# A change to a kernel

A Trainium2 kernel in Tile for eight cores. Each change is traced through the code before it is run; then its result is given, and at the end why.

## The inputs

From the reference program:

~~~python
kernel_name = 'mk_seq_preln_d1_jaxref_r4_00af31'
~~~

The reference program's inputs, by name, type and shape, before any split over the cores:

~~~text
L0_attn_x: bfloat16 [4, 2048, 256]
L0_attn_Wq: bfloat16 [256, 256]
L0_attn_bq: bfloat16 [256]
L0_attn_Wk: bfloat16 [256, 256]
L0_attn_bk: bfloat16 [256]
L0_attn_Wv: bfloat16 [256, 256]
L0_attn_bv: bfloat16 [256]
L0_attn_Wo: bfloat16 [256, 256]
L0_attn_bo: bfloat16 [256]
L0_ffn_W_r: bfloat16 [256, 256]
L0_ffn_W_k: bfloat16 [256, 256]
L0_ffn_W_v: bfloat16 [256, 256]
L0_ffn_mu_r: bfloat16 [256]
L0_ffn_mu_k: bfloat16 [256]
~~~

## The kernel

This version passes the check below.

~~~python
import contextlib
import numpy as np
import concourse.bass as bass
from concourse import mybir
from concourse.masks import make_identity
F32 = mybir.dt.float32
BF16 = mybir.dt.bfloat16
ACT = mybir.ActivationFunctionType
ALU = mybir.AluOpType
AX = mybir.AxisListType
E = 256
H = 16
N = 2048
NQ = 128
NT = 8
NB = 16
HORDER = (0, 2, 4, 6, 1, 3, 5, 7, 8, 10, 12, 14, 9, 11, 13, 15)
STAND_IN = 52.0
def input_shard_spec():
    return {"L0_attn_x": (("core_a", "core_b"), None, None)}
def kernel(tc, ins, outs):
    nc = tc.nc
    x = ins["L0_attn_x"]
    out = outs[0]
    pid = nc.sync.partition_id()
    half = nc.sync.snap(pid % 2)
    own = nc.sync.snap((pid % 2) * 1024)
    pe_half = nc.tensor.snap((nc.tensor.partition_id() % 2) * 128)
    halo = nc.sync.snap(2047 - (pid % 2) * 1024)
    with contextlib.ExitStack() as st:
        cst = st.enter_context(tc.tile_pool(name="cst", bufs=1))
        wk = st.enter_context(tc.tile_pool(name="wk", bufs=2))
        ps_s = st.enter_context(tc.psum_pool(name="ps_s", bufs=2))
        ps_a = st.enter_context(tc.psum_pool(name="ps_a", bufs=1))
        ps_m = st.enter_context(tc.psum_pool(name="ps_m", bufs=1))
        nc.scalar.preload_act_table(ACT.Exp)
        x_sb = cst.tile([128, NB, E], BF16, name="x_sb")
        xq = cst.tile([128, NT, E], BF16, name="xq")
        wnat = {}
        for w in ("L0_attn_Wk", "L0_attn_Wq", "L0_attn_Wv", "L0_attn_Wo", "L0_ffn_W_r", "L0_ffn_W_k", "L0_ffn_W_v"):
            wnat[w] = cst.tile([128, 2, E], BF16, name="n_" + w)
        def load_w(eng, w):
            eng.dma_start(out=wnat[w][:], in_=ins[w][:, :].rearrange("(o p) f -> p o f", p=128))
        xv = x[0, :, :].rearrange("(h b p) f -> p b h f", h=2, p=128)
        def load_x(b0):
            nc.sync.dma_start(out=x_sb[:, b0:b0 + 2, :], in_=xv[:, b0 // 2, :, :])
        def load_xh(b0, nb, h):
            nc.sync.dma_start(out=x_sb[:, b0:b0 + nb, :].rearrange("p (b h) f -> p b h f", h=2)[:, :, h, :],
                              in_=xv[:, b0 // 2:(b0 + nb) // 2, h, :])
        ident = cst.tile([128, 128], BF16, name="ident")
        make_identity(nc, ident[:])
        zt = cst.tile([128, 512], BF16, name="zt")
        nc.vector.memset(zt[:], 0.0)
        load_x(0)
        load_x(2)
        load_w(nc.scalar, "L0_attn_Wk")
        load_w(nc.scalar, "L0_attn_Wq")
        cols = cst.tile([128, 3, 2], BF16, name="cols")
        def load_col(k, vn):
            nc.gpsimd.dma_start(out=cols[:, k, :], in_=ins[vn][:].rearrange("(c p) -> p c", p=128),
                                allow_slow_non_contiguous=True)
        mhalf = cst.tile([128, 4], F32, name="mhalf")
        nc.gpsimd.memset(mhalf[:], -0.5)
        v_aug = cst.tile([128, NB, H, 17], BF16, name="v_aug")
        nc.gpsimd.memset(v_aug[:, :, :, 16:17], 1.0)
        load_col(0, "L0_attn_bq")
        chan = np.arange(128)
        par = (chan // 16) % 2
        hm = np.zeros((128, 8), np.float32)
        hm[chan, chan // 16] = 1.0
        ptab = nc.inline_tensor(np.concatenate([np.stack([1 - par, par], 1), hm], 1).astype(np.float32),
                                name="ptab")
        pm = cst.tile([128, 10], F32, name="pm")
        hmask = pm[:, 2:10]
        load_x(4)
        load_x(6)
        nc.sync.dma_start(out=pm[:], in_=ptab[:, :])
        load_w(nc.scalar, "L0_attn_Wv")
        bv_bc = cst.tile([128, E], BF16, name="bv_bc")
        bo_bc = cst.tile([128, E], BF16, name="bo_bc")
        nc.sync.dma_start(out=bv_bc[:], in_=ins["L0_attn_bv"][:].partition_broadcast(128))
        load_xh(8, 8, 0)
        load_xh(8, 8, 1)
        nc.sync.dma_start(out=xq[:], in_=x[0, bass.ds(own, 1024), :].rearrange("(b p) f -> p b f", p=128))
        hx = cst.tile([1, E], BF16, name="hx")
        nc.sync.dma_start(out=hx[:], in_=x[0, bass.ds(halo, 1), :])
        for w in ("L0_attn_Wo", "L0_ffn_W_r", "L0_ffn_W_k", "L0_ffn_W_v"):
            load_w(nc.sync, w)
        nc.sync.dma_start(out=bo_bc[:], in_=ins["L0_attn_bo"][:].partition_broadcast(128))
        table = nc.inline_tensor(np.array([[0.0], [1.0]], np.float32), name="half_table")
        halff = cst.tile([1, 1], F32, name="halff")
        nc.sync.dma_start(out=halff[:], in_=table[bass.ds(half, 1), :])
        wq = cst.tile([128, 2, 2, 2, 128], BF16, name="wq")
        nc.vector.memset(wq[:], 0.0)
        ones = cst.tile([128, 1], BF16, name="ones")
        rec_all = cst.tile([128, NT, H], F32, name="rec_all")
        rec_h = cst.tile([H, 1], F32, name="rec_h")
        yT = cst.tile([128, 2, NT * NQ + 1], BF16, name="yT")
        NP = 4
        pbuf = [cst.tile([128, 3 * 512], BF16, name=f"pbuf{i}") for i in range(NP)]
        bias_q = cst.tile([128, 2, 2], F32, name="bias_q")
        mu = cst.tile([128, 2, 2], F32, name="mu")
        mu1 = cst.tile([128, 2, 2], F32, name="mu1")
        xb = cst.tile([128, NT, E], F32, name="xb")
        wkT = cst.tile([128, 2, E], BF16, name="wkT")
        wvT = cst.tile([128, 2, E], BF16, name="wvT")
        woT = cst.tile([128, 2, E], BF16, name="woT")
        wrA = cst.tile([128, 2, E], BF16, name="wrA")
        wrB = cst.tile([128, 2, E], BF16, name="wrB")
        wkA = cst.tile([128, 2, E], BF16, name="wkA")
        wkB = cst.tile([128, 2, E], BF16, name="wkB")
        wv2 = cst.tile([128, 2, E], BF16, name="wv2")
        def wt_psum(w, bank):
            for ih in range(2):
                for oh in range(2):
                    nc.tensor.transpose(bank[:, ih * 256 + oh * 128: ih * 256 + oh * 128 + 128],
                                        wnat[w][:, oh, ih * 128:(ih + 1) * 128], ident[:])
            return bank[:, 0:512].rearrange("p (i o) -> p i o", i=2)
        def mbank(dt):
            n = 512 if dt == F32 else 1024
            return ps_m.tile([128, n], dt, name="m", tag="m")
        def warm(dst, k):
            for _ in range(k):
                nc.tensor.matmul(dst, lhsT=zt[:, 0:128], rhs=zt[:, 0:dst.shape[-1]], start=True, stop=True)
        def bn(src, npart=128, cnt=[0]):
            cnt[0] += 1
            bs = wk.tile([128, 6], F32, name="bs", tag="bs", bufs=8)
            nc.vector.bn_stats(out=bs[:npart], in_=src)
            return bs
        def rstd(var, n, npart, rs):
            ve = wk.tile([128, 4], F32, name="ve", tag="ve", bufs=4)
            nc.vector.tensor_scalar(out=ve[:npart, :n], in0=var, scalar1=1e-5, scalar2=None, op0=ALU.add)
            nc.gpsimd.tensor_tensor(out=rs, in0=ve[:npart, :n], in1=mhalf[:npart, :n], op=ALU.pow)
        def ln_apply(dst, src, mean, rs):
            nc.vector.tensor_scalar(out=dst, in0=src, scalar1=mean, scalar2=rs, op0=ALU.subtract, op1=ALU.mult)
        kT = cst.tile([128, 2, N], BF16, name="kT")
        qT = cst.tile([128, 2, 2, NT * NQ], BF16, name="qT")
        xnT = cst.tile([128, 2, N], BF16, name="xnT")
        xn_all = cst.tile([128, NB, E], BF16, name="xn_all")
        mv_all = cst.tile([128, NB, 2], F32, name="mv_all")
        rs_all = cst.tile([128, NB], F32, name="rs_all")
        nmr = cst.tile([128, NB], F32, name="nmr")
        bst = {}
        def stats(b):
            bst[b] = bn(x_sb[:, b, :])
        def aggr(b):
            nc.vector.bn_aggr(out=mv_all[:, b, :], in_=bst[b][:])
        def blk_rstd(b0, n):
            rstd(mv_all[:, b0:b0 + n, 1], n, 128, rs_all[:, b0:b0 + n])
        def v_apply(b):
            ln_apply(xn_all[:, b, :], x_sb[:, b, :], mv_all[:, b, 0:1], rs_all[:, b:b + 1])
        def blk_nmr(b0, n):
            sl = slice(b0, b0 + n)
            nc.vector.scalar_tensor_tensor(out=nmr[:, sl], in0=mv_all[:, sl, 0], scalar=-1.0, in1=rs_all[:, sl],
                                           op0=ALU.mult, op1=ALU.mult)
        def p_apply(b):
            nc.gpsimd.tensor_scalar(out=xn_all[:, b, :], in0=x_sb[:, b, :], scalar1=rs_all[:, b:b + 1],
                                    scalar2=nmr[:, b:b + 1], op0=ALU.mult, op1=ALU.add)
        def blk_tr(b0, n, bank, eng="dve"):
            for b in range(n):
                for i in range(2):
                    nc.tensor.transpose(bank[:, i * n * 128 + b * 128: i * n * 128 + b * 128 + 128],
                                        xn_all[:, b0 + b, i * 128:(i + 1) * 128], ident[:])
            dst = xnT[:, :, b0 * 128:(b0 + n) * 128]
            src = bank[:, 0:2 * n * 128].rearrange("p (i c) -> p i c", i=2)
            if eng == "act":
                nc.scalar.copy(dst, src)
            else:
                nc.vector.tensor_copy(dst, src)
        def half_k(G, b0, n, bank, eng="dve"):
            nc_ = n * 128
            for i in range(2):
                nc.tensor.matmul(bank[:, 0:nc_], lhsT=wkT[:, i, G * 128:(G + 1) * 128],
                                 rhs=xnT[:, i, b0 * 128:b0 * 128 + nc_], start=(i == 0), stop=(i == 1))
            dst = kT[:, G, b0 * 128:b0 * 128 + nc_]
            if eng == "act":
                nc.scalar.copy(dst, bank[:, 0:nc_])
            elif eng == "both":
                nc.scalar.copy(dst[:, 0:nc_ // 2], bank[:, 0:nc_ // 2])
                nc.vector.tensor_copy(dst[:, nc_ // 2:], bank[:, nc_ // 2:nc_])
            else:
                nc.vector.tensor_copy(dst, bank[:, 0:nc_])
        def quad_k(qd, G, bank):
            half_k(G, 4 * qd, 4, bank)
        def pair_v(kb, bank):
            for u in range(2):
                for i in range(2):
                    nc.tensor.matmul(bank[:, u * 256:(u + 1) * 256],
                                     lhsT=xnT[:, i, (kb + u) * 128:(kb + u + 1) * 128],
                                     rhs=wvT[:, i, :], start=(i == 0), stop=(i == 1))
            nc.vector.tensor_tensor(
                out=v_aug[:, kb:kb + 2, :, 0:16],
                in0=bank[:, 0:512].rearrange("p (u h d) -> p u h d", u=2, h=H),
                in1=bv_bc[:, :].rearrange("p (h d) -> p h d", h=H).unsqueeze(1).to_broadcast([128, 2, H, 16]),
                op=ALU.add)
        def q_mm(t, e, G, dst):
            for i in range(2):
                nc.tensor.matmul(dst, lhsT=wq[:, i, e, G, :], rhs=xnT[:, i, bass.ds(pe_half + 2 * t * NQ, NQ)],
                                 start=(i == 0), stop=(i == 1))
        def q_proj(t, e, bq):
            for G in range(2):
                q_mm(t, e, G, bq[:, G * NQ:(G + 1) * NQ])
            nc.vector.tensor_tensor(
                out=qT[:, e, :, t * NQ:(t + 1) * NQ], in0=bq[:, 0:2 * NQ].rearrange("p (g c) -> p g c", g=2),
                in1=bias_q[:, e, :].unsqueeze(2).to_broadcast([128, 2, NQ]), op=ALU.add)
        units = [(t, kq, h) for t in range(NT) for kq in range(4) for h in HORDER]
        chunks = [units[i:i + 3] for i in range(0, len(units), 3)]
        NC = len(chunks)
        acc = {}
        stile = {}
        def emit_s(n):
            ch = chunks[n]
            s = stile[n] = ps_s.tile([128, 3, 512], F32, name="s", tag="s")
            for i in range(4):
                for u, (t, kq, h) in enumerate(ch):
                    G, j, e = h // 8, (h % 8) // 2, h % 2
                    kb = 4 * kq + i
                    nc.tensor.matmul(s[:, u, i * NQ:(i + 1) * NQ],
                                     lhsT=kT[32 * j:32 * j + 32, G, kb * 128:(kb + 1) * 128],
                                     rhs=qT[32 * j:32 * j + 32, e, G, t * NQ:(t + 1) * NQ],
                                     start=True, stop=True)
        def emit_exp(n):
            p_ = pbuf[n % NP]
            nu = len(chunks[n])
            nc.scalar.activation(out=p_[:, 0:nu * 512], in_=stile[n][:, 0:nu, :].rearrange("p u c -> p (u c)"),
                                 func=ACT.Exp, bias=-STAND_IN)
        def emit_pv(n, extra):
            p_ = pbuf[n % NP]
            done = []
            for u, (t, kq, h) in enumerate(chunks[n]):
                first = kq == 0 and h == HORDER[0]
                last = kq == 3 and h == HORDER[-1]
                if first:
                    acc[t] = ps_a.tile([128, 512], F32, name="acc", tag="acc")
                for i in range(4):
                    o = (u * 4 + i) * NQ
                    nc.tensor.matmul(acc[t][:, h * 17:(h + 1) * 17], lhsT=p_[:, o:o + 128],
                                     rhs=v_aug[:, 4 * kq + i, h, :], start=first and i == 0, stop=last and i == 3,
                                     skip_group_check=True)
                if kq == 3 and h == HORDER[7]:
                    normalise(t, 0)
                if last:
                    normalise(t, 1)
                    done.append(t)
            if not done:
                for _ in range(extra):
                    nc.tensor.matmul(acc[t][:, 272:512], lhsT=zt[:, 0:128], rhs=zt[:, 0:240], start=False, stop=False,
                                     skip_group_check=True)
            return done
        hs_ = {}
        def normalise(t, G):
            a3 = acc[t][:, 136 * G:136 * G + 136].rearrange("p (h c) -> p h c", h=8)
            rec = rec_all[:, t, 8 * G:8 * G + 8]
            nc.vector.reciprocal(rec, a3[:, :, 16])
            hs = hs_[t, G] = wk.tile([128, 128], BF16, name=f"hs{G}", tag=f"hs{G}")
            nc.vector.tensor_tensor(out=hs[:].rearrange("p (h d) -> p h d", h=8), in0=a3[:, :, 0:16],
                                    in1=rec.unsqueeze(2).to_broadcast([128, 8, 16]), op=ALU.mult)
        def post(t):
            T = {}
            c0 = t * NQ + 1
            def s1(bt=None):
                bt = bt or mbank(BF16)
                hT = T["hT"] = wk.tile([128, 2, NQ], BF16, name="hT", tag="hT")
                for i in range(2):
                    nc.tensor.transpose(bt[:, i * 128:i * 128 + NQ], hs_[t, i][:], ident[:])
                nc.vector.tensor_copy(hT[:], bt[:, 0:256].rearrange("p (i c) -> p i c", i=2))
            def s2():
                bo, hT = mbank(F32), T["hT"]
                for i in range(2):
                    nc.tensor.matmul(bo[:, 0:256], lhsT=hT[:, i, :], rhs=woT[:, i, :], start=(i == 0), stop=(i == 1))
                x1 = T["x1"] = wk.tile([128, E], F32, name="x1", tag="x1", bufs=3)
                nc.vector.tensor_tensor(out=x1[:], in0=bo[:, 0:256], in1=xb[:, t, :], op=ALU.add)
                bs = bn(x1[:])
                mv = T["mv"] = wk.tile([128, 2], F32, name="mv2", tag="mv2")
                rs = T["rs"] = wk.tile([128, 1], F32, name="rs2", tag="rs2")
                nc.vector.bn_aggr(out=mv[:], in_=bs[:])
                rstd(mv[:, 1:2], 1, 128, rs[:])
            def s3():
                y = T["y"] = wk.tile([128, E], BF16, name="y", tag="y")
                ln_apply(y[:], T["x1"][:], T["mv"][:, 0:1], T["rs"][:, 0:1])
            def s4():
                bt, y = mbank(BF16), T["y"]
                for i in range(2):
                    nc.tensor.transpose(bt[:, i * 128:i * 128 + NQ], y[:, i * 128:(i + 1) * 128], ident[:])
                nc.vector.tensor_copy(yT[:, :, c0:c0 + NQ], bt[:, 0:256].rearrange("p (i c) -> p i c", i=2))
            def s5(o):
                bk = mbank(F32)
                for q, (wA, sh) in enumerate(((wkB, 0), (wkA, 1))):
                    for i in range(2):
                        nc.tensor.matmul(bk[:, 0:NQ], lhsT=wA[:, i, o * 128:(o + 1) * 128],
                                         rhs=yT[:, i, c0 - 1 + sh:c0 - 1 + sh + NQ],
                                         start=(q == 0 and i == 0), stop=(q == 1 and i == 1))
                if o == 0:
                    T["ka"] = wk.tile([128, 2, NQ], BF16, name="ka", tag="ka")
                u_ = wk.tile([128, NQ], F32, name="u_", tag="u_")
                nc.vector.tensor_scalar(out=u_[:], in0=bk[:, 0:NQ], scalar1=0.0, scalar2=None, op0=ALU.max)
                nc.vector.tensor_tensor(out=T["ka"][:, o, :], in0=u_[:], in1=u_[:], op=ALU.mult)
            def s6(q):
                if q == 0:
                    T["br"] = mbank(F32)
                wA, sh = ((wrB, 0), (wrA, 1))[q]
                for i in range(2):
                    nc.tensor.matmul(T["br"][:, 0:256], lhsT=yT[:, i, c0 - 1 + sh:c0 - 1 + sh + NQ], rhs=wA[:, i, :],
                                     start=(q == 0 and i == 0), stop=(q == 1 and i == 1))
            def s7():
                th = T["th"] = wk.tile([128, E], F32, name="th", tag="th")
                nc.scalar.activation(out=th[:], in_=T["br"][:, 0:256], func=ACT.Tanh, scale=0.5)
            def s8():
                bv, ka = mbank(F32), T["ka"]
                for o in range(2):
                    nc.tensor.matmul(bv[:, 0:256], lhsT=ka[:, o, :], rhs=wv2[:, o, :], start=(o == 0), stop=(o == 1))
                mm = wk.tile([128, E], F32, name="mm", tag="mm")
                nc.vector.scalar_tensor_tensor(out=mm[:], in0=T["th"][:], scalar=1.0, in1=bv[:, 0:256],
                                               op0=ALU.add, op1=ALU.mult)
                ob = T["ob"] = cst.tile([128, E], BF16, name=f"ob{t}")
                nc.vector.tensor_tensor(out=ob[:], in0=mm[:], in1=T["x1"][:], op=ALU.add)
            def s9():
                ob = T["ob"]
                ev = cst.tile([128, 8, E], BF16, name=f"ev{t}")
                with tc.collective(replica_groups=[list(range(8))], shared_outs=[ev[:]], sems=1) as cc:
                    (recv,) = cc.sems
                    inc = cc.remote_dma_broadcast_einops(ev[:], ob[:], remote_sem=recv, repeat="R p f -> S p R f")
                    cc.wait_inc(recv, inc, acquire=[ev[:]])
                ov = out[:, :, :].rearrange("b n f -> (b n) f").rearrange("(r n) f -> n r f", r=8)
                nc.sync.dma_start(out=ov[t * NQ:(t + 1) * NQ], in_=ev[:])
            d = 7 if t == 0 else 0
            return [(1, s1), (2, s2), (4, s3), (5, s4), (8 + d, lambda: s5(0)), (9 + d, lambda: s5(1)), (10 + d, lambda: s6(0)),
                    (11 + d, lambda: s6(1)), (12 + d, s7), (13 + d, s8), (14 + d, s9)]
        X = {}
        def h_q():
            b = mbank(F32)
            for G in range(2):
                for e in range(2):
                    for i in range(2):
                        nc.tensor.matmul(b[:, G:G + 1], lhsT=wq[:, i, e, G, :], rhs=xnT[:, i, N - 1:N],
                                         start=(e == 0 and i == 0), stop=(e == 1 and i == 1))
            qh = wk.tile([128, 2], F32, name="qh", tag="qh", bufs=1)
            nc.vector.scalar_tensor_tensor(out=qh[:], in0=cols[:, 0, :], scalar=4.0, in1=b[:, 0:2], op0=ALU.mult, op1=ALU.add)
            X["qd"] = wk.tile([128, 2, 8], BF16, name="qd", tag="qd", bufs=1)
            for G in range(2):
                nc.vector.tensor_scalar(out=X["qd"][:, G, :], in0=hmask, scalar1=qh[:, G:G + 1],
                                        scalar2=None, op0=ALU.mult)
        def h_s(part):
            if part == 0:
                X["s"] = mbank(F32)
            b = X["s"]
            for kb in range(8 * part, 8 * part + 8):
                for G in range(2):
                    nc.tensor.matmul(b[:, kb * 16 + G * 8:kb * 16 + G * 8 + 8], lhsT=kT[:, G, kb * 128:(kb + 1) * 128],
                                     rhs=X["qd"][:, G, :], start=True, stop=True)
        def h_exp():
            X["p"] = wk.tile([128, NB, H], BF16, name="ph", tag="ph", bufs=1)
            nc.scalar.activation(out=X["p"][:].rearrange("p k h -> p (k h)"), in_=X["s"][:, 0:256], func=ACT.Exp,
                                 bias=-STAND_IN)
        def h_pv(part):
            if part == 0:
                X["o"] = mbank(F32)
            b = X["o"]
            for kb in range(4 * part, 4 * part + 4):
                nc.tensor.matmul(b[0:H, 0:272], lhsT=X["p"][:, kb, :], rhs=v_aug[:, kb, :, :].rearrange("p h c -> p (h c)"),
                                 start=(kb == 0), stop=(kb == NB - 1))
            if part < 3:
                return
            o3 = b[0:H, 0:272].rearrange("p (h c) -> p h c", h=H)
            dg = wk.tile([H, H], F32, name="dg", tag="dg", bufs=1)
            nc.vector.tensor_tensor(out=dg[:], in0=o3[:, :, 16], in1=ident[0:H, 0:H], op=ALU.mult)
            nc.vector.tensor_reduce(out=rec_h[:], in_=dg[:], axis=AX.X, op=ALU.add)
            nc.vector.reciprocal(rec_h[:], rec_h[:])
            X["h"] = wk.tile([H, H, 16], BF16, name="hh", tag="hh", bufs=1)
            nc.vector.scalar_tensor_tensor(out=X["h"][:], in0=o3[:, :, 0:16], scalar=rec_h[:, 0:1],
                                           in1=ident[0:H, 0:H].unsqueeze(2).to_broadcast([H, H, 16]), op0=ALU.mult, op1=ALU.mult)
        def h_c():
            b = mbank(F32)
            for i in range(2):
                nc.tensor.matmul(b[:, i:i + 1], lhsT=X["h"][:, 8 * i:8 * i + 8, :].rearrange("p h d -> p (h d)"),
                                 rhs=ones[0:H, 0:1], start=True, stop=True)
            X["hc"] = wk.tile([128, 2], BF16, name="hc", tag="hc", bufs=1)
            nc.vector.tensor_copy(X["hc"][:], b[:, 0:2])
        def h_o():
            b = mbank(F32)
            for i in range(2):
                nc.tensor.matmul(b[0:1, 0:256], lhsT=X["hc"][:, i:i + 1], rhs=woT[:, i, :], start=(i == 0), stop=(i == 1))
            x1 = X["x1"] = wk.tile([1, E], F32, name="x1h", tag="x1h", bufs=1)
            nc.vector.tensor_tensor(out=x1[:], in0=b[0:1, 0:256], in1=bo_bc[0:1, :], op=ALU.add)
            nc.vector.tensor_tensor(out=x1[:], in0=x1[:], in1=hx[:], op=ALU.add)
            bs = bn(x1[:], 1)
            mv = X["mv"] = wk.tile([1, 2], F32, name="mvh", tag="mvh", bufs=1)
            rs = X["rs"] = wk.tile([1, 1], F32, name="rsh", tag="rsh", bufs=1)
            nc.vector.bn_aggr(out=mv[:], in_=bs[0:1])
            rstd(mv[:, 1:2], 1, 1, rs[:])
        def h_y():
            y = X["y"] = wk.tile([1, E], BF16, name="yh", tag="yh", bufs=1)
            ln_apply(y[:], X["x1"][:], X["mv"][:, 0:1], X["rs"][:, 0:1])
            X["m"] = wk.tile([1, 1], BF16, name="hf", tag="hf", bufs=1)
            nc.vector.tensor_copy(X["m"][:], halff[:])
        def h_t():
            b = mbank(F32)
            for i in range(2):
                nc.tensor.matmul(b[:, i:i + 1], lhsT=X["y"][:, i * 128:(i + 1) * 128], rhs=X["m"][:], start=True, stop=True)
            nc.vector.tensor_copy(yT[:, :, 0:1], b[:, 0:2].unsqueeze(2))
        ET = mybir.EngineType
        late = {}
        def later(n, f):
            late.setdefault(n, []).append(f)
        def w_late(k):
            a = wt_psum(("L0_attn_Wo", "L0_ffn_W_r", "L0_ffn_W_k", "L0_ffn_W_v")[k], mbank(BF16))
            if k == 0:
                nc.vector.tensor_copy(woT[:], a)
            elif k == 3:
                nc.vector.tensor_scalar(out=wv2[:], in0=a, scalar1=0.5, scalar2=None, op0=ALU.mult)
            else:
                A, B = ((wrA, wrB), (wkA, wkB))[k - 1]
                for i in range(2):
                    nc.vector.tensor_scalar(out=A[:, i, :], in0=a[:, i, :], scalar1=mu[:, k - 1, i:i + 1], scalar2=None, op0=ALU.mult)
                    nc.vector.tensor_scalar(out=B[:, i, :], in0=a[:, i, :], scalar1=mu1[:, k - 1, i:i + 1], scalar2=None, op0=ALU.mult)
        with tc.manual_schedule(engines={ET.PE, ET.Activation, ET.DVE, ET.Pool}):
            wmt = ps_m.tile([128, 512], F32, name="m", tag="m")
            warm(wmt[:], 6)
            for b0 in (0, 2):
                stats(b0)
                stats(b0 + 1)
                aggr(b0)
                aggr(b0 + 1)
                blk_rstd(b0, 2)
            wt = ps_s.tile([128, 3, 1024], BF16, name="wt", tag="s")
            a = wt_psum("L0_attn_Wk", wt[:, 0, :])
            nc.scalar.copy(wkT[:], a)
            a = wt_psum("L0_attn_Wq", wt[:, 1, :])
            for e in range(2):
                nc.scalar.mul(wq[:, :, e, :, :].rearrange("p i G (j e d) -> p i (G j) e d", e=2, d=16)[:, :, :, e, :],
                              a.rearrange("p i (m e d) -> p i m e d", e=2, d=16)[:, :, :, e, :], 4.0)
            warm(wmt[:], 2)
            v_apply(0)
            v_apply(1)
            v_apply(2)
            v_apply(3)
            r0 = ps_s.tile([128, 3, 1024], BF16, name="r0", tag="s")
            blk_tr(0, 2, r0[:, 0, :], "act")
            for e in range(2):
                nc.vector.tensor_scalar(out=bias_q[:, e, :], in0=cols[:, 0, :], scalar1=pm[:, e:e + 1], scalar2=4.0,
                                        op0=ALU.mult, op1=ALU.mult)
            bq = ps_a.tile([128, 512], F32, name="bq", tag="acc")
            q_mm(0, 0, 0, bq[:, 0:NQ])
            q_mm(0, 1, 0, bq[:, 2 * NQ:3 * NQ])
            blk_tr(2, 2, r0[:, 1, :], "dve")
            r1 = ps_s.tile([128, 3, 512], F32, name="r1", tag="s")
            half_k(0, 0, 2, r1[:, 0, :], "act")
            nc.vector.tensor_scalar(out=qT[:, 0, 0, 0:NQ], in0=bq[:, 0:NQ], scalar1=bias_q[:, 0, 0:1], scalar2=None, op0=ALU.add)
            half_k(0, 2, 2, r1[:, 1, :], "both")
            emit_s(0)
            nc.vector.tensor_scalar(out=qT[:, 1, 0, 0:NQ], in0=bq[:, 2 * NQ:3 * NQ], scalar1=bias_q[:, 1, 0:1], scalar2=None,
                                    op0=ALU.add)
            stats(4)
            stats(5)
            def first():
                bq2 = mbank(F32)
                q_mm(0, 0, 1, bq2[:, 0:NQ])
                q_mm(0, 1, 1, bq2[:, NQ:2 * NQ])
                nc.vector.tensor_tensor(out=qT[:, :, 1, 0:NQ], in0=bq2[:, 0:2 * NQ].rearrange("p (e c) -> p e c", e=2),
                                        in1=bias_q[:, :, 1:2].to_broadcast([128, 2, NQ]), op=ALU.add)
                quad_k(0, 1, mbank(F32))
                a = wt_psum("L0_attn_Wv", mbank(BF16))
                nc.vector.tensor_copy(wvT[:], a)
                pair_v(0, mbank(F32))
                pair_v(2, mbank(F32))
                for b in range(6, 8):
                    stats(b)
                for b in range(4, 8):
                    aggr(b)
                blk_rstd(4, 4)
            def st_pair(b):
                for k in range(2):
                    stats(b + k)
                for k in range(2):
                    aggr(b + k)
            def prep(qd):
                b0 = 4 * qd
                blk_nmr(b0, 4)
                for b in range(b0, b0 + 4):
                    p_apply(b)
            def misc_consts():
                nc.gpsimd.memset(ones[:], 1.0)
                nc.vector.tensor_copy(mu[:], cols[:, 1:3, :])
                nc.vector.tensor_scalar(out=mu1[:], in0=mu[:], scalar1=-1.0, scalar2=1.0, op0=ALU.mult, op1=ALU.add)
            def xb_add(t):
                nc.gpsimd.tensor_tensor(out=xb[:, t, :], in0=xq[:, t, :], in1=bo_bc[:], op=ALU.add)
            later(0, first)
            later(1, lambda: prep(1))
            for qd, n0 in ((1, 2), (2, 7), (3, 12)):
                later(n0, lambda qd=qd: blk_tr(4 * qd, 4, mbank(BF16)))
                later(n0 + 1, lambda qd=qd: quad_k(qd, 0, mbank(F32)))
                later(n0 + 2, lambda qd=qd: pair_v(4 * qd, mbank(F32)))
                later(n0 + 3, lambda qd=qd: pair_v(4 * qd + 2, mbank(F32)))
                later(n0 + 4, lambda qd=qd: quad_k(qd, 1, mbank(F32)))
            later(2, lambda: st_pair(8))
            later(3, lambda: st_pair(10))
            later(3, lambda: blk_rstd(8, 4))
            later(5, lambda: prep(2))
            later(6, lambda: st_pair(12))
            later(7, lambda: st_pair(14))
            later(7, lambda: blk_rstd(12, 4))
            later(9, lambda: prep(3))
            later(11, lambda: load_col(1, "L0_ffn_mu_r"))
            later(11, lambda: load_col(2, "L0_ffn_mu_k"))
            later(14, misc_consts)
            for t in range(NT):
                later(15 + t, lambda t=t: xb_add(t))
            for t in range(1, NT):
                b0 = {1: 0, 2: 8}.get(t, (64 * (t - 1)) // 3)
                for e in range(2):
                    later(b0 + 17 + e, lambda t=t, e=e: q_proj(t, e, mbank(F32)))
            for k, n in enumerate((15, 32, 34, 36)):
                later(n, lambda k=k: w_late(k))
            for n, f in ((19, h_q), (20, lambda: h_s(0)), (21, lambda: h_s(1)), (22, h_exp), (28, lambda: h_pv(0)),
                         (29, lambda: h_pv(1)), (30, lambda: h_pv(2)), (31, lambda: h_pv(3)), (32, h_c), (33, h_o),
                         (35, h_y), (36, h_t)):
                later(n, f)
            for n in range(NC + 1):
                if n < NC:
                    emit_exp(n)
                if n + 1 < NC:
                    emit_s(n + 1)
                if n > 0:
                    for t in emit_pv(n - 1, 0):
                        for k, f in post(t):
                            later(n + k, f)
                for f in late.pop(n, []):
                    f()
            for n in sorted(late):
                for f in late[n]:
                    f()
~~~

## The check

Each version is built for the chip and then run in the instruction-level simulator with its race detector on. The run must end, and the outputs must be finite and agree with the reference within bounds. A version can fail by a data race, a semaphore race, a deadlock, NaN or inf, wrong values, a read of memory that it has not written, or a refusal by the build. The simulator fills memory that was never written with NaN and refuses most reads of bytes that still belong to an earlier tile. Tile gives a tile its slot at its first write; tiles of one tag take their slots in the order in which the code first writes them, while other ready work may be reordered; a deadlock over slots is found when the kernel is built.

## Change 1, to the kernel above

~~~diff
--- before.py
+++ after.py
@@ -96,7 +96,7 @@
         rec_all = cst.tile([128, NT, H], F32, name="rec_all")
         rec_h = cst.tile([H, 1], F32, name="rec_h")
         yT = cst.tile([128, 2, NT * NQ + 1], BF16, name="yT")
-        NP = 4
+        NP = 8
         pbuf = [cst.tile([128, 3 * 512], BF16, name=f"pbuf{i}") for i in range(NP)]
         bias_q = cst.tile([128, 2, 2], F32, name="bias_q")
         mu = cst.tile([128, 2, 2], F32, name="mu")
@@ -400,6 +400,7 @@
             nc.vector.tensor_copy(yT[:, :, 0:1], b[:, 0:2].unsqueeze(2))
         ET = mybir.EngineType
         late = {}
+        early = {}
         def later(n, f):
             late.setdefault(n, []).append(f)
         def w_late(k):
@@ -415,7 +416,8 @@
                     nc.vector.tensor_scalar(out=B[:, i, :], in0=a[:, i, :], scalar1=mu1[:, k - 1, i:i + 1], scalar2=None, op0=ALU.mult)
         with tc.manual_schedule(engines={ET.PE, ET.Activation, ET.DVE, ET.Pool}):
             wmt = ps_m.tile([128, 512], F32, name="m", tag="m")
-            warm(wmt[:], 6)
+            nc.tensor.matmul(wmt[:, 0:128], lhsT=zt[:, 0:128], rhs=zt[:, bass.ds(pe_half, 128)], start=True, stop=True)
+            warm(wmt[:], 5)
             for b0 in (0, 2):
                 stats(b0)
                 stats(b0 + 1)
@@ -429,101 +431,122 @@
             for e in range(2):
                 nc.scalar.mul(wq[:, :, e, :, :].rearrange("p i G (j e d) -> p i (G j) e d", e=2, d=16)[:, :, :, e, :],
                               a.rearrange("p i (m e d) -> p i m e d", e=2, d=16)[:, :, :, e, :], 4.0)
-            warm(wmt[:], 2)
             v_apply(0)
             v_apply(1)
             v_apply(2)
             v_apply(3)
             r0 = ps_s.tile([128, 3, 1024], BF16, name="r0", tag="s")
+            warm(wmt[:], 1)
             blk_tr(0, 2, r0[:, 0, :], "act")
             for e in range(2):
                 nc.vector.tensor_scalar(out=bias_q[:, e, :], in0=cols[:, 0, :], scalar1=pm[:, e:e + 1], scalar2=4.0,
                                         op0=ALU.mult, op1=ALU.mult)
+            stats(4)
+            blk_tr(2, 2, r0[:, 1, :], "dve")
+            r1 = ps_s.tile([128, 3, 512], F32, name="r1", tag="s")
+            half_k(0, 0, 2, r1[:, 0, :], "act")
             bq = ps_a.tile([128, 512], F32, name="bq", tag="acc")
             q_mm(0, 0, 0, bq[:, 0:NQ])
             q_mm(0, 1, 0, bq[:, 2 * NQ:3 * NQ])
-            blk_tr(2, 2, r0[:, 1, :], "dve")
-            r1 = ps_s.tile([128, 3, 512], F32, name="r1", tag="s")
-            half_k(0, 0, 2, r1[:, 0, :], "act")
             nc.vector.tensor_scalar(out=qT[:, 0, 0, 0:NQ], in0=bq[:, 0:NQ], scalar1=bias_q[:, 0, 0:1], scalar2=None, op0=ALU.add)
             half_k(0, 2, 2, r1[:, 1, :], "both")
+            a = wt_psum("L0_attn_Wv", mbank(BF16))
+            nc.scalar.copy(wvT[:], a)
             emit_s(0)
             nc.vector.tensor_scalar(out=qT[:, 1, 0, 0:NQ], in0=bq[:, 2 * NQ:3 * NQ], scalar1=bias_q[:, 1, 0:1], scalar2=None,
                                     op0=ALU.add)
-            stats(4)
             stats(5)
+            stats(6)
+            stats(7)
+            for b in range(4, 8):
+                aggr(b)
+            blk_rstd(4, 4)
+            def abank():
+                return ps_a.tile([128, 512], F32, name="am", tag="acc")
             def first():
-                bq2 = mbank(F32)
+                bq2 = abank()
                 q_mm(0, 0, 1, bq2[:, 0:NQ])
                 q_mm(0, 1, 1, bq2[:, NQ:2 * NQ])
                 nc.vector.tensor_tensor(out=qT[:, :, 1, 0:NQ], in0=bq2[:, 0:2 * NQ].rearrange("p (e c) -> p e c", e=2),
                                         in1=bias_q[:, :, 1:2].to_broadcast([128, 2, NQ]), op=ALU.add)
                 quad_k(0, 1, mbank(F32))
-                a = wt_psum("L0_attn_Wv", mbank(BF16))
-                nc.vector.tensor_copy(wvT[:], a)
-                pair_v(0, mbank(F32))
-                pair_v(2, mbank(F32))
-                for b in range(6, 8):
-                    stats(b)
-                for b in range(4, 8):
-                    aggr(b)
-                blk_rstd(4, 4)
             def st_pair(b):
                 for k in range(2):
                     stats(b + k)
                 for k in range(2):
                     aggr(b + k)
-            def prep(qd):
+            def prep(qd, nv=0):
                 b0 = 4 * qd
                 blk_nmr(b0, 4)
-                for b in range(b0, b0 + 4):
+                for b in range(b0, b0 + 4 - nv):
                     p_apply(b)
+                for b in range(b0 + 4 - nv, b0 + 4):
+                    v_apply(b)
             def misc_consts():
                 nc.gpsimd.memset(ones[:], 1.0)
                 nc.vector.tensor_copy(mu[:], cols[:, 1:3, :])
                 nc.vector.tensor_scalar(out=mu1[:], in0=mu[:], scalar1=-1.0, scalar2=1.0, op0=ALU.mult, op1=ALU.add)
             def xb_add(t):
                 nc.gpsimd.tensor_tensor(out=xb[:, t, :], in0=xq[:, t, :], in1=bo_bc[:], op=ALU.add)
+            def tr4(qd):
+                bank = mbank(BF16)
+                blk_tr(4 * qd, 4, bank)
             later(0, first)
-            later(1, lambda: prep(1))
-            for qd, n0 in ((1, 2), (2, 7), (3, 12)):
-                later(n0, lambda qd=qd: blk_tr(4 * qd, 4, mbank(BF16)))
-                later(n0 + 1, lambda qd=qd: quad_k(qd, 0, mbank(F32)))
-                later(n0 + 2, lambda qd=qd: pair_v(4 * qd, mbank(F32)))
-                later(n0 + 3, lambda qd=qd: pair_v(4 * qd + 2, mbank(F32)))
-                later(n0 + 4, lambda qd=qd: quad_k(qd, 1, mbank(F32)))
+            later(2, lambda: prep(1, 2))
             later(2, lambda: st_pair(8))
+            later(3, lambda: tr4(1))
             later(3, lambda: st_pair(10))
             later(3, lambda: blk_rstd(8, 4))
+            early[4] = lambda: quad_k(1, 0, mbank(F32))
+            later(4, lambda: pair_v(0, abank()))
             later(5, lambda: prep(2))
+            later(5, lambda: pair_v(2, mbank(F32)))
+            later(5, lambda: pair_v(4, abank()))
+            later(6, lambda: quad_k(1, 1, mbank(F32)))
             later(6, lambda: st_pair(12))
-            later(7, lambda: st_pair(14))
-            later(7, lambda: blk_rstd(12, 4))
-            later(9, lambda: prep(3))
+            later(7, lambda: tr4(2))
+            later(8, lambda: quad_k(2, 0, mbank(F32)))
+            later(8, lambda: st_pair(14))
+            later(8, lambda: blk_rstd(12, 4))
+            later(9, lambda: pair_v(6, mbank(F32)))
+            later(10, lambda: pair_v(8, mbank(F32)))
+            later(10, lambda: prep(3))
+            later(11, lambda: quad_k(2, 1, mbank(F32)))
+            later(12, lambda: tr4(3))
+            later(13, lambda: quad_k(3, 0, mbank(F32)))
+            later(14, lambda: pair_v(10, mbank(F32)))
+            later(15, lambda: pair_v(12, mbank(F32)))
+            later(16, lambda: quad_k(3, 1, mbank(F32)))
+            later(17, lambda: pair_v(14, mbank(F32)))
             later(11, lambda: load_col(1, "L0_ffn_mu_r"))
             later(11, lambda: load_col(2, "L0_ffn_mu_k"))
             later(14, misc_consts)
             for t in range(NT):
                 later(15 + t, lambda t=t: xb_add(t))
             for t in range(1, NT):
-                b0 = {1: 0, 2: 8}.get(t, (64 * (t - 1)) // 3)
+                b0 = {1: 1, 2: 19}.get(t, (64 * (t - 1)) // 3)
                 for e in range(2):
                     later(b0 + 17 + e, lambda t=t, e=e: q_proj(t, e, mbank(F32)))
-            for k, n in enumerate((15, 32, 34, 36)):
+            for k, n in enumerate((24, 27, 28, 35)):
                 later(n, lambda k=k: w_late(k))
-            for n, f in ((19, h_q), (20, lambda: h_s(0)), (21, lambda: h_s(1)), (22, h_exp), (28, lambda: h_pv(0)),
-                         (29, lambda: h_pv(1)), (30, lambda: h_pv(2)), (31, lambda: h_pv(3)), (32, h_c), (33, h_o),
-                         (35, h_y), (36, h_t)):
+            for n, f in ((20, h_q), (21, lambda: h_s(0)), (22, lambda: h_s(1)), (23, h_exp), (30, lambda: h_pv(0)),
+                         (31, lambda: h_pv(1)), (32, lambda: h_pv(2)), (33, lambda: h_pv(3)), (34, h_c), (35, h_o),
+                         (37, h_y), (38, h_t)):
                 later(n, f)
+            pv = 0
             for n in range(NC + 1):
                 if n < NC:
                     emit_exp(n)
+                if n in early:
+                    early[n]()
                 if n + 1 < NC:
                     emit_s(n + 1)
-                if n > 0:
-                    for t in emit_pv(n - 1, 0):
+                lag = 6 if n < 18 else max(1, 6 - (n - 18) // 2)
+                while pv <= n - lag:
+                    for t in emit_pv(pv, 0):
                         for k, f in post(t):
                             later(n + k, f)
+                    pv += 1
                 for f in late.pop(n, []):
                     f()
             for n in sorted(late):
~~~

### Trace

1. The diff, hunk by hunk.
 - `NP = 8`: `pbuf` grows from 4 to 8 SBUF tiles of 3072 bytes per partition.
 - `early = {}`: a dictionary of work placed between the exp and the scores.
 - Warm-up: one matmul reads `zt[:, bass.ds(pe_half, 128)]`, then 5 warms; a later pair becomes one, after `r0` is declared (tag `m`).
 - Prologue: `stats(4)`, `bq` (tag `acc`), `blk_tr(2, ...)` and `half_k` change places; the Wv transposes take an `m` tile and ScalarE copies them to `wvT`; stats, aggr and rstd of blocks 4-7 move forward.
 - `abank()`: short tiles in tag `acc`, bufs=1.
 - `prep(qd, nv)`: the last nv blocks go to VectorE.
 - The `later` table is rewritten (tags `m` and `acc`, `kT`, `xnT`, `v_aug`), as are `q_proj`, `w_late` and the `h_*` steps.
 - Main loop: `emit_pv` lags by 6, falling to 1 through `pv`.

2. Space. SBUF in `cst`: `ev` 32768, `pbuf` now 24576, `v_aug` 8704, seven tiles of 8192 (`x_sb`, `xb`, `kT`, `qT`, `xnT`, `xn_all`, and the eight transposed weights together), `wnat` 7168, `xq`, `yT`, `ob` about 4 KiB each, small rest. That is near 146 KiB, with `wk` under 20 KiB. The Trainium skill's page on SBUF gives about 208 KiB usable on trn2. PSUM: `s` 2 x 3 banks, `acc` 1, `m` 1, which is 8 of 8; no tag was added.

3. New matmul operand. `pe_half` is 0 or 128, so `zt` columns 0..255 of 512 are read, after the memset of `zt`. The register belongs to the tensor engine, as in `q_mm`. The output is 128 fp32 columns of one bank.

4. Prologue, tag `s`: `wt`, `r0`, `r1`, `s0`. `r1` takes `wt`'s slot; its last readers, the `nc.scalar.mul` pair, precede it in the code. `s0` takes `r0`'s slot, whose two `blk_tr` copies precede. `s1` at n=0 takes `r1`'s, read by both `half_k` copies before. No slot waits for something behind it on an engine.

5. Prologue data. Does `q_mm(0, ...)` find its input? It reads `xnT` columns `pe_half`..+127, blocks 0-1, written by `blk_tr(0, 2, ...)`. `emit_s(0)` has heads 0, 2, 4: e=0, G=0, kb 0..3; `qT[:, 0, 0, 0:NQ]` and both `half_k` calls are ahead. `emit_s(1)` has heads 6, 1, 3, needing `qT[:, 1, 0, ...]`, written right after `emit_s(0)` in the prologue. The ScalarE/VectorE reads of one bank in "both" are a same-bank pair within one tile, which the framework orders.

6. Tag `m` in the prologue: `wmt`, whose last warm precedes `blk_tr(0, ...)`, then the Wv tile, then `quad_k(0, 1, ...)` at n=0. The Wv tile's only reader is `nc.scalar.copy(wvT[:], a)`, ahead of the first `emit_exp` on ScalarE. The bf16 transposes fill runs of 128 elements starting on even offsets.

7. Scores against keys; `emit_s(n+1)` runs at n, before `late[n]`. Each kq has 16 units, three per chunk.
 - kq=0, G=1: unit 8, chunk 2, emitted at n=1; `first` at 0 writes `kT` and `qT`.
 - kq=1, G=0: unit 16, chunk 5, emitted at n=4. Is `quad_k(1, 0)` too late, also at 4? `early[n]()` stands before `emit_s(n + 1)`, and `tr4(1)` ran at 3 after `prep(1, 2)` at 2.
 - kq=1, G=1: chunk 8 at n=7; keys at 6.
 - kq=2: chunk 10 at n=9, keys at 8 (`tr4(2)` at 7, prep at 5, rstd at 3); G=1 chunk 13 at n=12, keys at 11.
 - kq=3: chunk 16 at n=15, keys at 13 (`tr4(3)` 12, prep 10, rstd 8 after `st_pair(14)`); G=1 chunk 18 at n=17, keys at 16.
 - t=1: unit 64, chunk 21 at n=20; `q_proj` at 18 and 19. t=2: chunk 42 at n=41; `q_proj` at 36 and 37. From t=3 the formula is untouched.

8. `prep(1, 2)`: Pool applies 4 and 5, VectorE 6 and 7. `aggr` and `blk_rstd(4, 4)` are in the prologue, so `mv_all` and `rs_all` hold all four. The `bs` tag has 8 slots; blocks 4-7 need 4 at once.

9. Lag and values. n=6 gives pv 0; n=19 gives 13; n=20 (lag 5) gives 14 and 15; n=21 gives 16; n=22 (lag 4) 17 and 18; n=24 (lag 3) 20 and 21; n=28 reaches lag 1. The last, n=171, gives 170, and NC is 171, so no chunk is skipped or exceeded. Needs of `v_aug`: kq=0 at n=6, with `pair_v(0)` at 4 and `pair_v(2)` at 5; kq=1 from chunk 5 at n=11, pairs at 5 and 9; kq=2 from chunk 10 at n=16, pairs at 10 and 14; kq=3 from chunk 16 at n=21, pairs at 15 and 17.

10. `pbuf` reuse. Does `emit_exp(n)` overwrite an unread chunk? It replaces chunk n-8. With lag 6 that was read at iteration n-2. Eight buffers suffice.

11. Tag `acc`, one bank: `bq`, `bq2` at 0, `pair_v(0)` at 4, `pair_v(4)` at 5, `acc[0]` at 6. Is any `abank()` called while `acc[0]` is open? None after n=5. `acc[1]` starts at unit 64, in chunk 21 right after `normalise(0, 1)`. The first PV matmul has start=True; the PSUM page says that clears the whole bank's written bits, so later heads overwrite and then add, whatever the short tiles left.

12. Tag `m` holds over several iterations, the deadlock risk. `X["s"]` is open from 21 to 23: other users are `h_q` at 20 and `w_late(0)` at 24; nothing inside. `X["o"]` is open 30 to 33. Post(0) now begins at n=24: s1 25, s2 26, s4 29, s5 39 and 40, s6 41 and 42, s7 43, s8 44. `w_late` is at 24, 27, 28, 35, and `q_proj` at 36 and 37. Nothing falls in 30-33. `T["br"]`, 41 to 43: post(1) starts from chunk 42 at n=43, so its s1 is at 44. For t=2, s6 is at 74 and `q_proj(4)` at 81; later ones keep their old places.

13. Late readers. `woT` 24 before s2 at 26 and `h_o` at 35; `mu` at 14 before 27; `yT` column 0 at 38 by `h_t` before s5(0) at 39; wk weights 28, wr 27 before 41; `wv2` 35 before 44; `h_s` after all keys at 16; `h_pv` after all values at 17. Each writer is earlier.

14. Weighing. No step found a missing write, a trapped slot or an illegal operand. The riskiest new access is `abank()` sharing the single `acc` bank with the PV accumulator; `lag = 6 if n < 18` closes it, since `acc[0]` is not begun before n=6. The forecast is a pass; residual risk lies in tightly packed `m` slots.

Verdict before the run: it passes the check (chance of passing: 92 in 100).

### Result

The version passed the check.

## Why change 1 passed

A near version read memory that it had not written, or went out of bounds:

~~~text
concourse.bass_interp.WorkerFailure: Worker process crashed during simulation: 1 (exit code 1), 2 (exit code 1), 3 (exit code 1), 4 (exit code 1), 5 (exit code 1), 6 (exit code 1), 7 (exit code 1), 8 (exit code 1)
Worker 1 raised RuntimeError: Attempt to read data for sbuf tensor kT_186 (id: 50) accessed memory that's uninitialized
(The other workers' errors are in this exception's `raised`, and on stderr.)
~~~

From that version to this one:

~~~diff
--- before.py
+++ after.py
@@ -401,4 +401,5 @@
         ET = mybir.EngineType
         late = {}
+        early = {}
         def later(n, f):
             late.setdefault(n, []).append(f)
@@ -497,5 +498,5 @@
             later(3, lambda: st_pair(10))
             later(3, lambda: blk_rstd(8, 4))
-            later(4, lambda: quad_k(1, 0, mbank(F32)))
+            early[4] = lambda: quad_k(1, 0, mbank(F32))
             later(4, lambda: pair_v(0, abank()))
             later(5, lambda: prep(2))
@@ -537,4 +538,6 @@
                 if n < NC:
                     emit_exp(n)
+                if n in early:
+                    early[n]()
                 if n + 1 < NC:
                     emit_s(n + 1)
~~~

The version passes because every key, query and value write stands in the code ahead of its first read. The tightest place is iteration 4. There `emit_s(n + 1)` builds chunk 5, units 15, 16 and 17. Unit 16 is the first with kq=1 (head 0, G=0), so its scores read `kT[..., 0, kb * 128:(kb + 1) * 128]` for kb 4 to 7, columns 512 to 1023. Only `quad_k(1, 0, mbank(F32))` writes those columns for G=0. Stored as `early[4]`, it is called by `early[n]()` ahead of `emit_s(n + 1)`.

The near version used `later(4, lambda: quad_k(1, 0, mbank(F32)))`. The `late` list of iteration 4 runs after `emit_s(5)`, so the read was traced before any write of those bytes and had no producer to wait for. All eight workers crashed, and worker 1's error names `kT_186` as uninitialized. The message gives no columns, so these are the likely ones.

The deciding rule comes from the code: the order within one iteration is exp, early, scores, values, late. `tr4(1)` at 3 supplies the `xnT` blocks that this `quad_k` reads, and its `m` tile is released by the copy inside `blk_tr`.

The trace in hindsight. The forecast was right. Step 7 decided it: it asked of `quad_k(1, 0)` "too late, also at 4?" and closed the question with `early[n]()` before `emit_s(n + 1)`, the very line the near version lacked.

No step's conclusion is false, but one pairing in step 13 is loose: it sets the wk weights of 28 against 41, while `s5(0)` already reads `wkB` and `wkA` at 39, which is still later than 28. Recounted: 512 units give 171 chunks; chunks 5, 8, 10, 13, 16 and 18 are scored at n=4, 7, 9, 12, 15 and 17, with keys at 4 (early), 6, 8, 11, 13 and 16. The lag gives 14 and 15 at n=20, 20 and 21 at n=24, and reaches 1 at n=28.

Step 14 named `abank()` as the riskiest access; iteration 4 has less margin. The pass settles step 14's doubt about packed `m` slots, in the build and simulator only; a chip was not run.

To carry over. When a change retimes software-pipelined producers, compute for each consumer chunk the iteration that emits it, and where producer and consumer share an iteration, check which call comes first inside the loop body.
